# A change to a kernel

A Trainium2 kernel in Tile. Each change is traced through the code before it is run; then its result is given, and at the end why.

## The inputs

The reference program's inputs, by name, type and shape:

~~~text
x: float32 [16, 512, 512]
ctx_768: float32 [16, 120, 384]
g_xattn: float32 [1]
g_ffn: float32 [1]
L0_xattn_Wq: float32 [512, 512]
L0_xattn_bq: float32 [512]
L0_xattn_Wk: float32 [384, 512]
L0_xattn_bk: float32 [512]
L0_xattn_Wv: float32 [384, 512]
L0_xattn_bv: float32 [512]
L0_xattn_Wo: float32 [512, 512]
L0_xattn_bo: float32 [512]
L0_ffn_weight_q: int8 [512, 512]
L0_ffn_weight_scale: float32 [512]
L0_ffn_bias: float32 [512]
~~~

## The kernel

This version passes the check below.

~~~python
from contextlib import ExitStack
import concourse.bass as bass
import concourse.tile as tile
from concourse import mybir, bass_isa
from concourse.masks import make_identity
from concourse._compat import with_exitstack
FP = mybir.dt.float32
HP = mybir.dt.float16
I8 = mybir.dt.int8
I32 = mybir.dt.int32
AF = mybir.ActivationFunctionType
ALU = mybir.AluOpType
AX = mybir.AxisListType
PSUM = bass.MemoryType.PSUM
B, S, D, DC, KV = 16, 512, 512, 384, 120
NS = S // 128
NJ = 4
NG = 4
CQ = D // 128
CK = DC // 128
MAGIC = 12582912.0
PERIOD = 44.0
XBUFS = 5
QSBUFS = 4
XQ_SHARED = False
MSH = 2.0 ** -15
EXPMASK = 0x7F800000
@with_exitstack
def flamingo(ctx, tc, x, y, g_x, g_f, Wq, bq, Wk, bk, Wv, bv, Wo, bo, w8, wsc, fb, out):
    nc = tc.nc
    act, dve, pool, pe, sp = nc.scalar, nc.vector, nc.gpsimd, nc.tensor, nc.sync
    cp = ctx.enter_context(tc.tile_pool(name="const", bufs=1))
    xp = ctx.enter_context(tc.tile_pool(name="xp", bufs=XBUFS))
    fp = ctx.enter_context(tc.tile_pool(name="fp", bufs=2))
    ffp = ctx.enter_context(tc.tile_pool(name="ffp", bufs=4))
    hp = ctx.enter_context(tc.tile_pool(name="hp", bufs=1))
    qsp = ctx.enter_context(tc.tile_pool(name="qsp", bufs=QSBUFS))
    pp = ctx.enter_context(tc.tile_pool(name="pp", bufs=4))
    op = ctx.enter_context(tc.tile_pool(name="op", bufs=4))
    sm = ctx.enter_context(tc.tile_pool(name="sm", bufs=3))
    ps_s = ctx.enter_context(tc.tile_pool(name="ps_s", bufs=1, space=PSUM))
    ps_o = ctx.enter_context(tc.tile_pool(name="ps_o", bufs=1, space=PSUM))
    ps_g = ctx.enter_context(tc.tile_pool(name="ps_g", bufs=4, space=PSUM))
    x_v = x.rearrange("b (p s) d -> b p s d", s=NS)
    o_v = out.rearrange("b (p s) d -> b p s d", s=NS)
    xt = {}
    def load_x(b):
        xt[b] = xp.tile([128, NS, D], FP, tag="x", name=f"x{b}")
        sp.dma_start(out=xt[b], in_=x_v[b])
    load_x(0)
    wf_q = [pp.tile([128, 2, D], FP, tag="P", name=f"wfq{i}") for i in range(2)]
    for i in range(2):
        act.dma_start(out=wf_q[i], in_=Wq[256 * i : 256 * i + 256, :].rearrange("(c p) n -> p c n", p=128))
    bias3 = cp.tile([128, 3, NJ], FP)
    for i, v in enumerate((bq, bk, bv)):
        act.dma_start(out=bias3[:, i, :], in_=v.rearrange("(j p) -> p j", p=128))
    gates = cp.tile([128, 2], FP)
    act.dma_start(out=gates[:, 0:1], in_=g_x.partition_broadcast(128))
    act.dma_start(out=gates[:, 1:2], in_=g_f.partition_broadcast(128))
    tg = cp.tile([128, 2], FP)
    act.activation(tg, gates, AF.Tanh)
    mhalf = cp.tile([128, NS], FP)
    pool.memset(mhalf, -0.5)
    magic = cp.tile([128, 1], FP)
    pool.memset(magic, MAGIC)
    ident = cp.tile([128, 128], HP)
    make_identity(nc, ident)
    sel = cp.tile([KV, NG, 32], FP)
    pool.memset(sel, 0.0)
    for g in range(NG):
        pool.memset(sel[:, g].rearrange("p (a b) -> p a b", b=NG)[:, :, g : g + 1], 1.0)
    ks = [cp.tile([97, NG, NJ, KV], HP, name=f"ks{i}") for i in range(2)]
    kd = cp.tile([128, NJ, NG, KV], HP)
    pool.memset(kd, 0.0)
    yhl = cp.tile([128, 2, DC], HP)
    for i in range(2):
        pool.memset(ks[i][96:97], -(2.0 ** 15))
    pool.memset(yhl, 0.0)
    stat = cp.tile([128, 8], FP)
    sall = cp.tile([128, 8], FP)
    part = cp.tile([128, 8], FP)
    def amax(dst, src, ax):
        dve.tensor_reduce(dst, src, ax, ALU.max, apply_absolute_value=True)
    for i in range(2):
        amax(part[:, i : i + 1], wf_q[i], AX.XY)
    dve.tensor_tensor(stat[:, 0:1], part[:, 0:1], part[:, 1:2], ALU.max)
    amax(stat[:, 1:2], bias3[:, 0, :], AX.X)
    pool.partition_all_reduce(sall[:, 0:2], stat[:, 0:2], 128, bass_isa.ReduceOp.max)
    def pow2(dst, src):
        dve.tensor_scalar(dst, src, 1e-12, None, ALU.max)
        dve.tensor_single_scalar(dst.bitcast(I32), dst.bitcast(I32), EXPMASK, ALU.bitwise_and)
    tq = cp.tile([128, 1], FP)
    dve.scalar_tensor_tensor(tq, sall[:, 1:2], 1.0 / 512, sall[:, 0:1], ALU.mult, ALU.add)
    p_q = cp.tile([128, 1], FP)
    pow2(p_q, tq)
    s_q = cp.tile([128, 1], FP)
    dve.reciprocal(s_q, p_q)
    dve.tensor_scalar(s_q, s_q, 8.0, None, ALU.mult)
    bq4 = cp.tile([128, NJ], FP)
    dve.tensor_scalar(bq4, bias3[:, 0, :], s_q, 4.0, ALU.mult, ALU.mult)
    w_q = cp.tile([128, 2, CQ, D], HP)
    w_k = cp.tile([128, 2, CK, D], HP)
    w_v = cp.tile([128, 2, CK, D], HP)
    w_o = cp.tile([128, 2, CQ, D], HP)
    def split(wt, c0, n, src, s):
        act.activation(wt[:, 0, c0 : c0 + n, :], src, AF.Copy, scale=s)
        dve.scalar_tensor_tensor(
            wt[:, 1, c0 : c0 + n, :], src, s, wt[:, 0, c0 : c0 + n, :], ALU.mult, ALU.subtract
        )
    for i in range(2):
        split(w_q, 2 * i, 2, wf_q[i], s_q)
    y_f = y.rearrange("b k d -> (b k d)").rearrange("(p f) -> p f", p=128)
    NYF = B * KV * DC // 128
    yp = cp.tile([128, 6], FP)
    for i in range(6):
        yt = qsp.tile([128, NYF // 6], FP, tag="qs", name=f"ys{i}")
        sp.dma_start(out=yt, in_=y_f[:, i * (NYF // 6) : (i + 1) * (NYF // 6)])
        amax(yp[:, i : i + 1], yt, AX.X)
    amax(stat[:, 7:8], yp, AX.X)
    def load_k(w, nm):
        ts = [pp.tile([128, 2, D], FP, tag="P", name=f"wf{nm}{i}") for i in range(2)]
        act.dma_start(out=ts[0], in_=w[0:256, :].rearrange("(c p) n -> p c n", p=128))
        act.dma_start(out=ts[1][:, 0:1, :], in_=w[256:384, :].rearrange("(c p) n -> p c n", p=128))
        return ts
    wf_k = load_k(Wk, "k")
    wf_v = load_k(Wv, "v")
    for i, ts in ((2, wf_k), (4, wf_v)):
        amax(part[:, i : i + 1], ts[0], AX.XY)
        amax(part[:, i + 1 : i + 2], ts[1][:, 0, :], AX.X)
        dve.tensor_tensor(stat[:, i : i + 1], part[:, i : i + 1], part[:, i + 1 : i + 2], ALU.max)
    amax(stat[:, 3:4], bias3[:, 1, :], AX.X)
    amax(stat[:, 5:6], bias3[:, 2, :], AX.X)
    wf_o = [hp.tile([128, 2, D], FP, tag=t, name=f"wfo{i}") for i, t in enumerate(("oh", "ol"))]
    for j in range(NJ):
        for i in range(2):
            act.dma_start(
                out=wf_o[i][32 * j : 32 * j + 32],
                in_=Wo[128 * j + 64 * i : 128 * j + 64 * i + 64, :].rearrange("(g d) n -> d g n", d=32),
            )
    for i in range(2):
        amax(part[:, i : i + 1], wf_o[i], AX.XY)
    dve.tensor_tensor(stat[:, 6:7], part[:, 0:1], part[:, 1:2], ALU.max)
    pool.partition_all_reduce(sall[:, 2:8], stat[:, 2:8], 128, bass_isa.ReduceOp.max)
    pv = cp.tile([128, 6], FP)
    dve.tensor_scalar(pv[:, 0:1], sall[:, 2:3], 1e-12, None, ALU.max)
    dve.tensor_scalar(pv[:, 1:2], sall[:, 4:5], 1e-12, None, ALU.max)
    dve.tensor_scalar(pv[:, 2:4], sall[:, 6:8], 1e-12, None, ALU.max)
    ay = cp.tile([128, 1], FP)
    dve.tensor_scalar(ay, sall[:, 7:8], float(DC), None, ALU.mult)
    dve.scalar_tensor_tensor(pv[:, 4:5], sall[:, 2:3], ay, sall[:, 3:4], ALU.mult, ALU.add)
    dve.scalar_tensor_tensor(pv[:, 5:6], sall[:, 4:5], ay, sall[:, 5:6], ALU.mult, ALU.add)
    pow2(pv, pv)
    iv = cp.tile([128, 6], FP)
    dve.reciprocal(iv, pv)
    s8 = cp.tile([128, 4], FP)
    dve.tensor_scalar(s8, iv[:, 0:4], 8.0, None, ALU.mult)
    s_y = s8[:, 3:4]
    py64 = cp.tile([128, 1], FP)
    dve.tensor_scalar(py64, pv[:, 3:4], 1.0 / 64, None, ALU.mult)
    s_k = cp.tile([128, 1], FP)
    dve.tensor_scalar(s_k, iv[:, 4:5], 2.0 ** 9, None, ALU.mult)
    c_k = cp.tile([128, 1], FP)
    dve.scalar_tensor_tensor(c_k, pv[:, 0:1], py64, s_k, ALU.mult, ALU.mult)
    c_v = cp.tile([128, 1], FP)
    dve.tensor_tensor(c_v, pv[:, 1:2], py64, ALU.mult)
    bks = cp.tile([128, NJ], FP)
    dve.tensor_scalar(bks, bias3[:, 1, :], s_k, None, ALU.mult)
    s_o = cp.tile([128, 1], FP)
    dve.tensor_scalar(s_o, iv[:, 5:6], 2.0 ** 13, None, ALU.mult)
    c_o = cp.tile([128, 1], FP)
    dve.scalar_tensor_tensor(c_o, pv[:, 5:6], 2.0 ** -16, pv[:, 2:3], ALU.mult, ALU.mult)
    dve.tensor_tensor(c_o, c_o, tg[:, 0:1], ALU.mult)
    e_s = cp.tile([128, 1], FP)
    dve.scalar_tensor_tensor(e_s, pv[:, 4:5], (32.0 ** -0.5) / (32.0 * 512.0), p_q, ALU.mult, ALU.mult)
    split(w_k, 0, 2, wf_k[0], s8[:, 0:1])
    split(w_k, 2, 1, wf_k[1][:, 0:1, :], s8[:, 0:1])
    split(w_v, 0, 2, wf_v[0], s8[:, 1:2])
    split(w_v, 2, 1, wf_v[1][:, 0:1, :], s8[:, 1:2])
    for i in range(2):
        split(w_o, 2 * i, 2, wf_o[i], s8[:, 2:3])
    bvb = cp.tile([KV, D], FP)
    act.dma_start(out=bvb, in_=bv.partition_broadcast(KV))
    bob = cp.tile([128, D], FP)
    act.dma_start(out=bob, in_=bo.partition_broadcast(128))
    wsg = cp.tile([128, D], FP)
    act.dma_start(out=wsg, in_=wsc.partition_broadcast(128))
    fbb = cp.tile([128, D], FP)
    act.dma_start(out=fbb, in_=fb.partition_broadcast(128))
    dve.tensor_scalar(bob, bob, tg[:, 0:1], None, ALU.mult)
    dve.tensor_scalar(wsg, wsg, tg[:, 1:2], None, ALU.mult)
    dve.tensor_scalar(fbb, fbb, tg[:, 1:2], None, ALU.mult)
    w8t = pp.tile([128, CQ * D // 4], I32, tag="P", name="w8t")
    act.dma_start(out=w8t.rearrange("p (c n) -> p c n", c=CQ), in_=w8.rearrange("(c p) n -> p c n", p=128))
    w8h = pp.tile([128, CQ * D], HP, tag="P", name="w8h")
    pool.tensor_copy(w8h, w8t.bitcast(I8))
    w_f = cp.tile([128, CQ * CQ, 128], HP)
    sp.dma_start_transpose(w_f, w8h)
    w_fv = w_f.rearrange("p (o i) n -> p i o n", i=CQ)
    plan = []
    def at(t, f, *args):
        plan.append((t, len(plan), f, args))
    def rstd_of(mv, tagp):
        ve = sm.tile([128, NS], FP, tag=tagp + "ve", name="ve")
        pool.tensor_scalar(ve, mv[:, :, 1], 1e-5, None, ALU.add)
        r0 = sm.tile([128, NS], FP, tag=tagp + "r0", name="r0")
        pool.tensor_tensor(r0, ve, mhalf, ALU.pow)
        t = sm.tile([128, NS], FP, tag=tagp + "t", name="t")
        pool.tensor_tensor(t, r0, r0, ALU.mult)
        pool.tensor_tensor(t, t, ve, ALU.mult)
        pool.tensor_scalar(t, t, -0.5, 1.5, ALU.mult, ALU.add)
        return r0, t
    xT, V, QS, qhl, OT = {}, {}, {}, {}, {}
    def plan_A(b, T):
        box = {}
        def stats(s):
            if s == 0:
                box["st"] = sm.tile([128, NS, 6], FP, tag="st1", name="st1")
                box["mv"] = sm.tile([128, NS, 2], FP, tag="mv1", name="mv1")
            dve.bn_stats(box["st"][:, s, :], xt[b][:, s, :])
            dve.bn_aggr(box["mv"][:, s, :], box["st"][:, s, :])
        def scal1():
            box["rt"] = rstd_of(box["mv"], "a")
        def scal2():
            box["r4"] = sm.tile([128, NS], FP, tag="r4", name="r4")
            dve.scalar_tensor_tensor(box["r4"], box["rt"][0], 4.0, box["rt"][1], ALU.mult, ALU.mult)
        def norm(s):
            box["xf", s] = ffp.tile([128, D], FP, tag="f", name="xf")
            dve.tensor_scalar(
                box["xf", s], xt[b][:, s, :], box["mv"][:, s, 0:1], box["r4"][:, s : s + 1],
                ALU.subtract, ALU.mult,
            )
        def high(s):
            if s == 0:
                box["xh"] = hp.tile([128, NS, D], HP, tag="xh", name="xh")
            act.activation(box["xh"][:, s, :], box["xf", s], AF.Copy)
        def low(s):
            if s == 0:
                box["xl"] = hp.tile([128, NS, D], HP, tag="xl", name="xl")
            pool.tensor_tensor(box["xl"][:, s, :], box["xf", s], box["xh"][:, s, :], ALU.subtract)
        def addb(s):
            pool.tensor_tensor(xt[b][:, s, :], xt[b][:, s, :], bob, ALU.add)
        def tr(i):
            t = hp.tile([128, NS * CQ, 128], HP, tag=f"xT{i}", name=f"xT{i}")
            sp.dma_start_transpose(t, box[("xh", "xl")[i]].rearrange("p s d -> p (s d)"))
            xT[b, i] = t.rearrange("d (s c) p -> d c s p", c=CQ)
        if b:
            at(T - 66, load_x, b)
        for s in range(NS):
            at(T - 60 + s, stats, s)
        at(T - 55.9, scal1)
        at(T - 54.5, scal2)
        for s in range(NS):
            at(T - 54 + 2.5 * s, norm, s)
            at(T - 53.4 + 2.5 * s, high, s)
            at(T - 52.7 + 2.5 * s, low, s)
            at(T - 22 + 3 * s, addb, s)
        at(T - 44.5, tr, 0)
        at(T - 43.5, tr, 1)
    def plan_K(b, T):
        i = b % 2
        box = {}
        def ld():
            box["y"] = hp.tile([KV, DC], FP, tag="y", name="yt")
            sp.dma_start(out=box["y"], in_=y[b])
        def yhigh():
            act.activation(yhl[0:KV, 0, :], box["y"], AF.Copy, scale=s_y[0:KV])
        def ylow():
            dve.scalar_tensor_tensor(
                yhl[0:KV, 1, :], box["y"], s_y[0:KV], yhl[0:KV, 0, :], ALU.mult, ALU.subtract
            )
        def tr():
            box["yT"] = hp.tile([128, 2, CK, 128], HP, tag="yT", name="yT")
            sp.dma_start_transpose(
                box["yT"].rearrange("d h c p -> d (h c) p"), yhl.rearrange("p h d -> p (h d)")
            )
        def kproj():
            yT = box["yT"]
            pk = ps_g.tile([128, NJ, KV], FP, tag="g", name="pk")
            for j in range(NJ):
                n = 0
                for c in range(CK):
                    for (wi, yi) in ((0, 0), (0, 1), (1, 0)):
                        pe.matmul(
                            pk[:, j, :], w_k[:, wi, c, 128 * j : 128 * j + 128], yT[:, yi, c, 0:KV],
                            start=n == 0, stop=n == 3 * CK - 1,
                        )
                        n += 1
            box["pk"] = pk
        def kfull():
            box["kf"] = hp.tile([128, NJ, KV], FP, tag="kf", name="kf")
            dve.scalar_tensor_tensor(
                box["kf"], box["pk"], c_k, bks.unsqueeze(2).to_broadcast([128, NJ, KV]),
                ALU.mult, ALU.add,
            )
        def khigh():
            box["kh"] = hp.tile([128, NJ, KV], HP, tag="kh", name="kh")
            act.activation(box["kh"], box["kf"], AF.Copy)
        def klow():
            box["kl"] = hp.tile([128, NJ, KV], HP, tag="kl", name="kl")
            pool.tensor_tensor(box["kl"], box["kf"], box["kh"], ALU.subtract)
        def dkd(g):
            r = slice(32 * g, 32 * g + 32)
            sp.dma_start(out=kd[r, :, g, :], in_=box["kh"][r])
        def dks(g):
            r = slice(32 * g, 32 * g + 32)
            sp.dma_start(out=ks[i][0:32, g], in_=box["kh"][r])
            sp.dma_start(out=ks[i][32:64, g], in_=box["kh"][r])
            sp.dma_start(out=ks[i][64:96, g], in_=box["kl"][r])
        def vproj():
            yT = box["yT"]
            box["pv"] = pvv = ps_g.tile([KV, D], FP, tag="g", name="pvv")
            n = 0
            for c in range(CK):
                for (yi, wi) in ((0, 0), (0, 1), (1, 0)):
                    pe.matmul(
                        pvv, yT[:, yi, c, 0:KV], w_v[:, wi, c, :], start=n == 0, stop=n == 3 * CK - 1
                    )
                    n += 1
        def vfull():
            V[b] = fp.tile([KV, D], FP, tag="V", name="V")
            dve.scalar_tensor_tensor(V[b], box["pv"], c_v[0:KV], bvb, ALU.mult, ALU.add)
        at(T - 72, ld)
        at(T - 58, yhigh)
        at(T - 57, ylow)
        at(T - 56, tr)
        at(T - 52, kproj)
        at(T - 49.8, kfull)
        at(T - 49, khigh)
        at(T - 48.4, klow)
        for g in range(NG):
            at(T - 48.3 + 0.7 * g, dkd, g)
            at(T - 42 + 2 * g, dks, g)
        at(T - 14, vproj)
        at(T - 11.5, vfull)
    def plan_Q(b, T):
        box = {}
        def proj(j):
            box["p", j] = pq = ps_g.tile([128, S], FP, tag="g", name="pq")
            n = 0
            for c in range(CQ):
                for (wi, xi) in ((0, 0), (0, 1), (1, 0)):
                    pe.matmul(
                        pq.rearrange("p (s t) -> p s t", t=128),
                        w_q[:, wi, c, 128 * j : 128 * j + 128], xT[b, xi][:, c],
                        start=n == 0, stop=n == 3 * CQ - 1,
                    )
                    n += 1
        def high(j):
            if j == 0:
                qhl[b] = fp.tile([128, NJ, S], HP, tag="qh", name="qh")
            act.activation(qhl[b][:, j, :], box["p", j], AF.Identity, bias=bq4[:, j : j + 1])
        def low(j):
            if j == 0:
                box["ql"] = hp.tile([128, NJ, S], HP, tag="xl", name="ql")
            dve.scalar_tensor_tensor(
                box["ql"][:, j, :], box["p", j], bq4[:, j : j + 1], qhl[b][:, j, :],
                ALU.add, ALU.subtract,
            )
        def stack(g):
            t = qsp.tile([97, NJ, S], HP, tag="qs", name=f"qs{b}_{g}")
            QS[b, g] = t
            r = slice(32 * g, 32 * g + 32)
            sp.dma_start(out=t[0:32], in_=qhl[b][r])
            sp.dma_start(out=t[32:64], in_=box["ql"][r])
            sp.dma_start(out=t[64:96], in_=qhl[b][r])
        def mx(j, s):
            box["m", j, s] = pm = ps_g.tile([128, NG, KV], FP, tag="g", name="pm")
            pe.matmul(pm, qhl[b][:, j, 128 * s : 128 * s + 128], kd[:, j], start=True, stop=True)
        def red(j, s):
            if j == 0 and s == 0:
                box["M"] = sm.tile([128, NS, NG, NJ], FP, tag="M", name="M")
            dve.tensor_reduce(box["M"][:, s, :, j], box["m", j, s], AX.X, ALU.max)
        def mh():
            box["Mh"] = sm.tile([128, NS, NG * NJ], HP, tag="Mh", name="Mh")
            dve.tensor_scalar(box["Mh"], box["M"].rearrange("p s g j -> p s (g j)"), MSH, None, ALU.mult)
        def mt():
            box["pmt"] = pmt = ps_g.tile([16, S], FP, tag="g", name="pmt")
            for s in range(NS):
                pe.matmul(pmt[:, 128 * s : 128 * s + 128], box["Mh"][:, s, :], ident, start=True, stop=True)
        def me():
            box["mT"] = hp.tile([16, S], HP, tag="mT", name="mT")
            act.activation(box["mT"], box["pmt"], AF.Copy)
        def row(g):
            sp.dma_start(out=QS[b, g][96:97], in_=box["mT"][4 * g : 4 * g + 4, :])
        for j in range(NJ):
            t = T - 40 + 6.5 * j
            at(t, proj, j)
            at(t + 2.8, high, j)
            at(t + 3.5, low, j)
            for s in range(NS):
                at(t + 4 + 1.4 * s, mx, j, s)
                at(t + 4.4 + 1.4 * s, red, j, s)
        for g in range(NG):
            at(T - 16.3 + 2 * g, stack, g)
            at(T - 8.3 + 0.7 * g, row, g)
        at(T - 11.4, mh)
        at(T - 11.0, mt)
        at(T - 10.5, me)
    def plan_D(b, T):
        i = b % 2
        box = {}
        P = {}
        def sc(g, h):
            box["s", g, h] = pss = ps_s.tile([KV, 2, S], FP, tag="s", name="pss")
            for k in range(2):
                j = 2 * h + k
                pe.matmul(pss[:, k, :], ks[i][:, g, j, :], QS[b, g][:, j, :], start=True, stop=True)
        def ex(g, h):
            P[g, h] = pp.tile([KV, 2, S], FP, tag="P", name="P")
            act.activation(P[g, h], box["s", g, h], AF.Exp, scale=e_s[0:KV])
        def av(g):
            if g == 0:
                box["den"] = ps_o.tile([128, S], FP, tag="den", name="den")
            box["o"] = po = ps_o.tile([128, S], FP, tag="o", name="po")
            for j in range(NJ):
                r = slice(32 * j, 32 * j + 32)
                pe.matmul(po[r], V[b][:, 128 * j + 32 * g : 128 * j + 32 * g + 32],
                          P[g, j // 2][:, j % 2, :], start=True, stop=True, tile_position=(0, 32 * j))
            for j in range(NJ):
                r = slice(32 * j, 32 * j + 32)
                pe.matmul(box["den"][r], sel[:, g, :], P[g, j // 2][:, j % 2, :],
                          start=g == 0, stop=g == NG - 1, tile_position=(0, 32 * j))
        def ev(g):
            box["u", g] = op.tile([128, S], FP, tag="ou", name="ou")
            act.activation(box["u", g], box["o"], AF.Copy, scale=s_o)
        def rec():
            box["rc"] = hp.tile([128, S], FP, tag="rc", name="rc")
            dve.reciprocal(box["rc"], box["den"])
        def shuf(g):
            box["R", g] = ffp.tile([128, D], FP, tag="f", name="R")
            dve.stream_shuffle(box["R", g], box["rc"], [g] * 32)
        def mul(g):
            pool.tensor_tensor(box["u", g], box["u", g], box["R", g], ALU.mult)
        def high(g):
            if g == 0:
                OT[b, 0] = hp.tile([128, NG, S], HP, tag="oh", name="oh")
            act.activation(OT[b, 0][:, g, :], box["u", g], AF.Copy)
        def low(g):
            if g == 0:
                OT[b, 1] = hp.tile([128, NG, S], HP, tag="ol", name="ol")
            pool.tensor_tensor(OT[b, 1][:, g, :], box["u", g], OT[b, 0][:, g, :], ALU.subtract)
        for g in range(NG):
            for h in range(2):
                t = T + 5.5 * (2 * g + h)
                at(t, sc, g, h)
                at(t + 0.6, ex, g, h)
            at(T + 5.5 * (2 * g + 1) + 2.6, av, g)
            at(T + 5.5 * (2 * g + 1) + 4.7, ev, g)
            at(T + 46.8 + 2.0 * g, shuf, g)
            at(T + 47.5 + 2.5 * g, mul, g)
            at(T + 48.9 + 2.5 * g, high, g)
            at(T + 50.1 + 2.5 * g, low, g)
        at(T + 43.3, rec)
    def plan_W(b, T):
        box = {}
        def wo(s):
            box["w", s] = pw = ps_g.tile([128, D], FP, tag="g", name="pw")
            n = 0
            for g in range(NG):
                for (oi, wi) in ((0, 0), (0, 1), (1, 0)):
                    pe.matmul(pw, OT[b, oi][:, g, 128 * s : 128 * s + 128], w_o[:, wi, g, :],
                              start=n == 0, stop=n == 3 * NG - 1)
                    n += 1
        def res(s):
            x1 = xt[b][:, s, :]
            dve.scalar_tensor_tensor(x1, box["w", s], c_o, x1, ALU.mult, ALU.add)
            if s == 0:
                for k, n in (("st", 6), ("mv", 2)):
                    box[k] = sm.tile([128, NS, n], FP, tag=k + "2", name=k)
                for k in ("am", "nm"):
                    box[k] = sm.tile([128, NS], FP, tag=k, name=k)
            dve.bn_stats(box["st"][:, s, :], x1)
            dve.bn_aggr(box["mv"][:, s, :], box["st"][:, s, :])
        def neg(s):
            pool.tensor_scalar(box["nm"][:, s : s + 1], box["mv"][:, s, 0:1], -1.0, None, ALU.mult)
        def cen(s):
            if s == 0:
                box["xc"] = hp.tile([128, NS, D], FP, tag="xc", name="xc")
            act.activation(box["xc"][:, s, :], xt[b][:, s, :], AF.Identity, bias=box["nm"][:, s : s + 1])
        def mxa(s):
            amax(box["am"][:, s : s + 1], box["xc"][:, s, :], AX.X)
        def addb(s):
            pool.tensor_tensor(xt[b][:, s, :], xt[b][:, s, :], fbb, ALU.add)
        def scal1():
            r0, t = rstd_of(box["mv"], "w")
            box["r"] = sm.tile([128, NS], FP, tag="r2", name="r2")
            pool.tensor_tensor(box["r"], r0, t, ALU.mult)
        def scal2():
            a = sm.tile([128, NS], FP, tag="a2", name="a2")
            dve.tensor_tensor(a, box["am"], box["r"], ALU.mult)
            dve.tensor_scalar(a, a, 1e-6, None, ALU.max)
            box["xs"] = sm.tile([128, NS], FP, tag="xs", name="xs")
            pool.tensor_scalar(box["xs"], a, 1.0 / 127.0, None, ALU.mult)
            ra = sm.tile([128, NS], FP, tag="ra", name="ra")
            dve.reciprocal(ra, a)
            box["qs"] = sm.tile([128, NS], FP, tag="qsc", name="qsc")
            dve.scalar_tensor_tensor(box["qs"], ra, 127.0, box["r"], ALU.mult, ALU.mult)
        def quant(s):
            xc = box["xc"]
            act.activation(xc[:, s, :], xc[:, s, :], AF.Identity, bias=magic, scale=box["qs"][:, s : s + 1])
        def integ(s):
            if s == 0:
                box["q"] = hp.tile([128, NS, D], HP, tag="xT0" if XQ_SHARED else "xq", name="xq")
            dve.tensor_scalar(box["q"][:, s, :], box["xc"][:, s, :], MAGIC, None, ALU.subtract)
        def tr():
            box["T"] = hp.tile([128, NS * CQ, 128], HP, tag="xqT", name="xqT")
            sp.dma_start_transpose(box["T"], box["q"].rearrange("p s d -> p (s d)"))
        def ffn(s):
            box["f", s] = pf = ps_g.tile([128, D], FP, tag="g", name="pf")
            for c in range(CQ):
                pe.matmul(pf.rearrange("p (o n) -> p o n", n=128), box["T"][:, s * CQ + c, :],
                          w_fv[:, c], start=c == 0, stop=c == CQ - 1)
        def deq(s):
            box["t", s] = ffp.tile([128, D], FP, tag="f", name="t")
            dve.scalar_tensor_tensor(
                box["t", s], box["f", s], box["xs"][:, s : s + 1], wsg, ALU.mult, ALU.mult
            )
        def fin(s):
            pool.tensor_tensor(xt[b][:, s, :], xt[b][:, s, :], box["t", s], ALU.add)
        def store():
            sp.dma_start(out=o_v[b], in_=xt[b])
        for s in range(NS):
            t = T + 60 + 6.2 * s
            at(t, wo, s)
            at(t + 2.7, res, s)
            at(t + 4.1, neg, s)
            at(t + 4.3, cen, s)
            at(t + 5.0, mxa, s)
            at(T + 87 + 1.3 * s, addb, s)
            at(T + 86.7 + 0.9 * s, quant, s)
            at(T + 87.5 + 0.9 * s, integ, s)
            at(T + 95.5 + 4 * s, ffn, s)
            at(T + 96.6 + 4 * s, deq, s)
            at(T + 97.4 + 4 * s, fin, s)
        at(T + 83.2, scal1)
        at(T + 85.8, scal2)
        at(T + 91, tr)
        at(T + 111, store)
    for b in range(B):
        for p in (plan_A, plan_K, plan_Q, plan_D, plan_W):
            p(b, PERIOD * b)
    for _, _, f, args in sorted(plan, key=lambda p: p[:2]):
        f(*args)
_INS = [
    "x", "ctx_768", "g_xattn", "g_ffn", "L0_xattn_Wq", "L0_xattn_bq", "L0_xattn_Wk", "L0_xattn_bk",
    "L0_xattn_Wv", "L0_xattn_bv", "L0_xattn_Wo", "L0_xattn_bo", "L0_ffn_weight_q",
    "L0_ffn_weight_scale", "L0_ffn_bias",
]
def build(nc, args):
    with tile.TileContext(nc) as tc, tc.manual_schedule():
        flamingo(tc, *args)
def kernel(**inputs):
    import numpy as _np
    import concourse.bacc as _bacc
    from concourse.bass_utils import run_bass_kernel_spmd as _run
    nc = _bacc.Bacc("TRN2", target_bir_lowering=False, num_devices=1)
    arrays, args = {}, []
    for name in _INS:
        a = _np.ascontiguousarray(inputs[name])
        if a.dtype.itemsize == 1:
            a = a.view(_np.int32)
        arrays[f"in_{name}_dram"] = a
        args.append(
            nc.dram_tensor(f"in_{name}_dram", a.shape, mybir.dt.from_np(a.dtype), kind="ExternalInput").ap()
        )
    args.append(nc.dram_tensor("out_0_dram", (B, S, D), FP, kind="ExternalOutput").ap())
    build(nc, args)
    r = _run(nc, [arrays], core_ids=[0])
    return r.results[0]["out_0_dram"]
~~~

## The check

Each version is built for the chip and then run in the instruction-level simulator with its race detector on. The run must end, and the outputs must be finite and agree with the reference within bounds. A version can fail by a data race, a semaphore race, a deadlock, NaN or inf, wrong values, a read of memory that it has not written, or a refusal by the build. The simulator fills memory that was never written with NaN and refuses most reads of bytes that still belong to an earlier tile. Tile gives a tile its slot at its first write; tiles of one tag take their slots in the order in which the code first writes them, while other ready work may be reordered; a deadlock over slots is found when the kernel is built.

## Change 1, to the kernel above

~~~diff
--- before.py
+++ after.py
@@ -20,7 +20,8 @@
 CK = DC // 128
 MAGIC = 12582912.0
 PERIOD = 44.0
-XBUFS = 5
+PBUFS = 5
+XBUFS = 4
 QSBUFS = 4
 XQ_SHARED = False
 MSH = 2.0 ** -15
@@ -35,7 +36,7 @@
     ffp = ctx.enter_context(tc.tile_pool(name="ffp", bufs=4))
     hp = ctx.enter_context(tc.tile_pool(name="hp", bufs=1))
     qsp = ctx.enter_context(tc.tile_pool(name="qsp", bufs=QSBUFS))
-    pp = ctx.enter_context(tc.tile_pool(name="pp", bufs=4))
+    pp = ctx.enter_context(tc.tile_pool(name="pp", bufs=PBUFS))
     op = ctx.enter_context(tc.tile_pool(name="op", bufs=4))
     sm = ctx.enter_context(tc.tile_pool(name="sm", bufs=3))
     ps_s = ctx.enter_context(tc.tile_pool(name="ps_s", bufs=1, space=PSUM))
@@ -244,18 +245,18 @@
             sp.dma_start_transpose(t, box[("xh", "xl")[i]].rearrange("p s d -> p (s d)"))
             xT[b, i] = t.rearrange("d (s c) p -> d c s p", c=CQ)
         if b:
-            at(T - 66, load_x, b)
+            at(T - 54, load_x, b)
         for s in range(NS):
-            at(T - 60 + s, stats, s)
-        at(T - 55.9, scal1)
-        at(T - 54.5, scal2)
+            at(T - 47 + s, stats, s)
+        at(T - 42.9, scal1)
+        at(T - 41.5, scal2)
         for s in range(NS):
-            at(T - 54 + 2.5 * s, norm, s)
-            at(T - 53.4 + 2.5 * s, high, s)
-            at(T - 52.7 + 2.5 * s, low, s)
-            at(T - 22 + 3 * s, addb, s)
-        at(T - 44.5, tr, 0)
-        at(T - 43.5, tr, 1)
+            at(T - 41.4 + 2 * s, norm, s)
+            at(T - 40.9 + 2 * s, high, s)
+            at(T - 40.3 + 2 * s, low, s)
+            at(T - 12 + 3 * s, addb, s)
+        at(T - 33, tr, 0)
+        at(T - 32, tr, 1)
     def plan_K(b, T):
         i = b % 2
         box = {}
@@ -319,19 +320,19 @@
         def vfull():
             V[b] = fp.tile([KV, D], FP, tag="V", name="V")
             dve.scalar_tensor_tensor(V[b], box["pv"], c_v[0:KV], bvb, ALU.mult, ALU.add)
-        at(T - 72, ld)
-        at(T - 58, yhigh)
-        at(T - 57, ylow)
-        at(T - 56, tr)
-        at(T - 52, kproj)
-        at(T - 49.8, kfull)
-        at(T - 49, khigh)
-        at(T - 48.4, klow)
+        at(T - 60, ld)
+        at(T - 52, yhigh)
+        at(T - 51, ylow)
+        at(T - 50, tr)
+        at(T - 43.9, kproj)
+        at(T - 41.8, kfull)
+        at(T - 41, khigh)
+        at(T - 40.4, klow)
         for g in range(NG):
-            at(T - 48.3 + 0.7 * g, dkd, g)
-            at(T - 42 + 2 * g, dks, g)
-        at(T - 14, vproj)
-        at(T - 11.5, vfull)
+            at(T - 40 + 0.7 * g, dkd, g)
+            at(T - 30 + 2 * g, dks, g)
+        at(T + 0.1, vproj)
+        at(T + 2.2, vfull)
     def plan_Q(b, T):
         box = {}
         def proj(j):
@@ -383,19 +384,20 @@
         def row(g):
             sp.dma_start(out=QS[b, g][96:97], in_=box["mT"][4 * g : 4 * g + 4, :])
         for j in range(NJ):
-            t = T - 40 + 6.5 * j
+            t = T - 27 + 2.7 * j
             at(t, proj, j)
-            at(t + 2.8, high, j)
-            at(t + 3.5, low, j)
+            at(t + 2.7, high, j)
+            at(t + 3.4, low, j)
             for s in range(NS):
-                at(t + 4 + 1.4 * s, mx, j, s)
-                at(t + 4.4 + 1.4 * s, red, j, s)
+                n = NS * j + s
+                at(T - 23 + 1.1 * n, mx, j, s)
+                at(T - 22.6 + 1.1 * n, red, j, s)
         for g in range(NG):
-            at(T - 16.3 + 2 * g, stack, g)
-            at(T - 8.3 + 0.7 * g, row, g)
-        at(T - 11.4, mh)
-        at(T - 11.0, mt)
-        at(T - 10.5, me)
+            at(T - 14.5 + 2 * g, stack, g)
+            at(T - 4.2 + 0.7 * g, row, g)
+        at(T - 5.6, mh)
+        at(T - 5.4, mt)
+        at(T - 4.9, me)
     def plan_D(b, T):
         i = b % 2
         box = {}
@@ -441,16 +443,16 @@
             pool.tensor_tensor(OT[b, 1][:, g, :], box["u", g], OT[b, 0][:, g, :], ALU.subtract)
         for g in range(NG):
             for h in range(2):
-                t = T + 5.5 * (2 * g + h)
+                t = T + 3 + 1.8 * (2 * g + h)
                 at(t, sc, g, h)
                 at(t + 0.6, ex, g, h)
-            at(T + 5.5 * (2 * g + 1) + 2.6, av, g)
-            at(T + 5.5 * (2 * g + 1) + 4.7, ev, g)
-            at(T + 46.8 + 2.0 * g, shuf, g)
-            at(T + 47.5 + 2.5 * g, mul, g)
-            at(T + 48.9 + 2.5 * g, high, g)
-            at(T + 50.1 + 2.5 * g, low, g)
-        at(T + 43.3, rec)
+            at(t + 1.6, av, g)
+            at(t + 3.6, ev, g)
+            at(T + 22.5 + 0.7 * g, shuf, g)
+            at(T + 23.2 + 2.4 * g, mul, g)
+            at(T + 24.4 + 2.4 * g, high, g)
+            at(T + 25.7 + 2.4 * g, low, g)
+        at(T + 19, rec)
     def plan_W(b, T):
         box = {}
         def wo(s):
@@ -520,22 +522,22 @@
         def store():
             sp.dma_start(out=o_v[b], in_=xt[b])
         for s in range(NS):
-            t = T + 60 + 6.2 * s
+            t = T + 31 + 2.8 * s
             at(t, wo, s)
             at(t + 2.7, res, s)
             at(t + 4.1, neg, s)
             at(t + 4.3, cen, s)
             at(t + 5.0, mxa, s)
-            at(T + 87 + 1.3 * s, addb, s)
-            at(T + 86.7 + 0.9 * s, quant, s)
-            at(T + 87.5 + 0.9 * s, integ, s)
-            at(T + 95.5 + 4 * s, ffn, s)
-            at(T + 96.6 + 4 * s, deq, s)
-            at(T + 97.4 + 4 * s, fin, s)
-        at(T + 83.2, scal1)
-        at(T + 85.8, scal2)
-        at(T + 91, tr)
-        at(T + 111, store)
+            at(T + 49 + 1.3 * s, addb, s)
+            at(T + 47 + 0.8 * s, quant, s)
+            at(T + 47.8 + 0.8 * s, integ, s)
+            at(T + 71 + 1 * s, ffn, s)
+            at(T + 72 + 1 * s, deq, s)
+            at(T + 72.8 + 1.3 * s, fin, s)
+        at(T + 44.3, scal1)
+        at(T + 45.8, scal2)
+        at(T + 51, tr)
+        at(T + 80, store)
     for b in range(B):
         for p in (plan_A, plan_K, plan_Q, plan_D, plan_W):
             p(b, PERIOD * b)
~~~

### Trace

1. Hunks in order.
- Constants: `PBUFS = 5` is new and `XBUFS` goes 5 to 4; `pp` takes `bufs=PBUFS` (tag "P").
- `plan_A`: new times for load, stats, norm, high, low, addb and tr; tags x, f, xh, xl, xT0, xT1.
- `plan_K`: new times; tags y, yT, kf, kh, kl, V, one "g" bank each for pk and pvv, and `kd`, `ks`.
- `plan_Q`: projections 2.7 apart, maxima spread over 16 slots of 1.1; tags g, qh, xl (ql), qs, M, Mh, mT.
- `plan_D`: sc every 1.8, av and ev closer, rec at T+19, and shuf, mul, high, low from T+22.5; tags s, den, o, P, ou, rc, f, oh, ol.
- `plan_W`: wo from T+31 every 2.8, quant at T+47, ffn at T+71, store at T+80; tags g, xc, xq, xqT, f.
No instruction body, operand or shape changes.

2. Space. An x tile is 4·512·4 = 8192 B per partition and a P tile is 2·512·4 = 4096 B. The change gives back 8192 and takes 4096, so use falls by 4096 B. PSUM pools are untouched: ps_s 2 banks, ps_o 2, ps_g 4, which is 8. Closed.

3. x with four slots. Load is at T-54 and store at T+80. Batch b+4 loads at T+176-54 = T+122, after store b. At T+78, when b+3 loads, the live tiles are b, b+1, b+2 and b+3. Four slots suffice.

4. `plan_A` order. stats(3) is at T-44, scal1 at T-42.9, scal2 at T-41.5, norm(0) at T-41.4, high(0) at T-40.9, low(0) at T-40.3. The last low is at T-34.3, before tr at T-33 and T-32. proj(0) at T-27 reads xT after both. xl goes to ql at T-23.6, after tr(1). ql's last reader is stack(3) at T-8.5, and the next xl is at T+3.7. Closed.

5. yT has one slot. tr is at T-50, kproj at T-43.9, but vproj is now at T+0.1, while tr of b+1 comes at T-6. Does the new transpose wait on something behind it? It waits for vproj(b), which is on PE. PE work between T-6 and T+0.1 is mt(b) at T-5.4 and wo(3) of b-1 at T-4.6; neither needs an SP transfer queued behind tr(b+1). row(b) sits behind it on SP, but its reader sc(b) is at T+3, after vproj(b).

kproj(b+1) at 44(b+1)-43.9 nominally ties with vproj(b) at 44b+0.1. The double 43.9 lies slightly below 43.9 (44.0-43.9 gives 0.1000…0014), so kproj's exact time is never earlier. If rounding makes them equal, the lower plan index puts vproj(b) first. The transpose is late, but there is no cycle.

6. `plan_K` remainder. kh is written at T-41, read by dkd until T-37.9 and dks until T-24, and rewritten at T+3. `kd` is written from T-40 and read by mx from T-23 to T-6.5; the next write is at T+4. V is written at T+2.2 and av(0) reads it at T+6.4. Closed.

7. `plan_Q`. mx(j,0) is at T-23+4.4j and high(j) at T-24.3+2.7j, so each column is written before use. high(3) is at T-16.2 and low(3) at T-15.5, before stack(0) at T-14.5. red(15) at T-6.1 precedes mh at T-5.6, mt at T-5.4, me at T-4.9 and rows to T-2.1. sc(0,0) is at T+3. The qs slots are last read at T+15.6 and next written at T+29.5.

8. ps_g, four banks. The crowded stretch is T+17 to T+42. At T+25.4 (the fifth mx of b+1) pq2 is live until T+25.8 and pq3 until T+28.5; the two preceding pm tiles were reduced at T+23.6 and T+24.7, so two slots of the free pool are available. At T+28, pf1 follows deq(0) by plan index; pq3, pf1 and pm6 are live. At T+36.6, pw2 follows pw1's reader at T+36.5. At most four are live; no slot cycle appears.

9. Tag f, four slots. xf at T+2.6..8.6, R at T+22.5..24.6 read by mul at T+23.2, 25.6, 28, 30.4; t of b-1 at T+28, 29, 30, 31, each after the mul of the matching R. Closed.

10. `plan_D` first half. In `at(t + 1.6, av, g)` the t is the one of h=1, so av(g) is at T+6.4+3.6g, after ex(g,1) at T+5.4+3.6g. ev(g) at T+8.4+3.6g precedes av(g+1) at T+10+3.6g, so the single o bank is free. av(3) at T+17.2 precedes rec at T+19. P: av(0) at T+6.4 releases two before ex(1,0) at T+7.2.

11. `plan_D` second half against wo. high(g) at T+24.4+2.4g gives 24.4, 26.8, 29.2, 31.6. low(g) at T+25.7+2.4g gives 25.7, 28.1, 30.5, 32.9. wo(0) is at `t = T + 31 + 2.8 * s`, that is T+31. It executes `for g in range(NG)` with `OT[b, oi][:, g, 128 * s : 128 * s + 128]`, so g runs to 3 and oi over 0 and 1.

Who has written `OT[b, 0][:, 3, :]` and `OT[b, 1][:, 3, :]` by then? `f(*args)` runs in sorted time order: low(2) at 30.5, wo(0) at 31, high(3) at 31.6, low(3) at 32.9, wo(1) at 33.8. Nobody has written the g=3 quarter. The old times were low(3) at T+57.6 and wo(0) at T+60, in the right order.

12. Does dependency tracking repair this? Tile derives order from the accesses as traced. A read traced before its writer gets no wait on that writer; high(3) instead waits for wo(0) to finish reading. So the order is fixed, but the wrong way round: not a race. For b = 0 the tags oh and ol have one slot each in `hp`, previously held by `wf_o`. The tile OT[0,0] takes the slot at high(0), and its g=3 quarter (512 fp16, 1024 B per partition) still carries the earlier tile's bytes. wo(0) reads columns 0..127 of that quarter in both tiles. Later batches repeat it over the previous batch's bytes.

13. Could the build stop earlier? The added edges are wo(0) before high(3) and low(3). wo(0) needs only high and low 0..2, so no cycle forms. mul(3) at T+30.4 is independent.

14. `plan_W` rest. res(3) T+42.1, scal1 T+44.3, mxa(3) T+44.4, scal2 T+45.8, quant from T+47, integ(3) T+50.2, tr T+51, ffn T+71. xqT is rewritten at T+95, after ffn(3) at T+74. xc is rewritten at T+79.3. fin(3) at T+76.7 precedes the store. Closed.

15. Weighing. The yT overlap only delays. The read in step 11 is certain on every schedule, since the emitted order itself puts wo(0) before the writers of group 3, and it is met in batch 0. The forecast is that the build completes and the simulator refuses wo(0)'s read of the g=3 part of OT, before any wrong output could be compared.

Verdict before the run: it reads memory that it has not written, or goes out of bounds (chance of passing: 4 in 100).

### Result

The version read memory that it had not written, or went out of bounds.

~~~text
RuntimeError: Attempt to read data for sbuf tensor oh_790 (id: 131) accessed memory that's potentially conflicting with
  - wfo0_193 (line 134, id: 42)
~~~

## Trying a fix

Steps 11 and 12 found this fault: tile `oh_790` is OT[0,0], and the bytes it has not written still belong to `wfo0_193`. The repair must put high(3) and low(3) before T+31. Moving `wo` past T+32.9 instead would carry mxa(3) beyond scal2.

~~~diff
--- before.py
+++ after.py
@@ -450,7 +450,7 @@
             at(t + 3.6, ev, g)
             at(T + 22.5 + 0.7 * g, shuf, g)
-            at(T + 23.2 + 2.4 * g, mul, g)
-            at(T + 24.4 + 2.4 * g, high, g)
-            at(T + 25.7 + 2.4 * g, low, g)
+            at(T + 23.2 + 1.7 * g, mul, g)
+            at(T + 24.4 + 1.7 * g, high, g)
+            at(T + 25.7 + 1.7 * g, low, g)
         at(T + 19, rec)
     def plan_W(b, T):
~~~

high(3) moves to T+29.5 and low(3) to T+30.8, both before wo(0) at T+31, so all four quarters of both OT tiles are written. Each mul still follows its shuf, and the f slots are released no later than before. Space is unchanged. The remaining risk is a second fault in the tighter timetable, mainly the yT transpose that waits for vproj; the order there shows no cycle. Chance of passing: 84 in 100.

The patched version passed the check.

The patched version passes: `high` and `low` write all four groups before wo(0) is traced. That cures the fault and keeps the whole of change 1's timetable except three spacings; it was not run on a chip. "The repair must put high(3) and low(3) before T+31" is too strong. Later `wo` times would also do, and mxa(3) passes scal2 if the 2.8 spacing and scal2's T+45.8 both stay.

## Why change 1 failed

`plan` is run as `sorted(plan, key=lambda p: p[:2])`, so the time in each `at` sets the order in which accesses are traced, and that order must put each writer before its reader. Before the change, low(3) at T+57.6 against wo(0) at T+60 protected every group that wo loops over.

A chip would be harmed too (not run): in batch 0 the g=3 matmuls of wo(0) would multiply stale weight bytes, and in later batches the previous batch's group 3.

The trace in hindsight. The forecast was right. Steps 11 and 12 decided it, and both hold: the first gave the order of the writers and wo(0), the second named the earlier holder of the slots. Step 12's account of how tracking treats a read traced before its writer rests on builder behaviour that is not printed; the message fits it. The doubt in step 5, where the `yT` transpose of b+1 at T-6 is placed before vproj(b) at T+0.1, stands unchanged in the patched version, so that pass settles it under the check. The slot counts in steps 3, 8 and 9 also led to no deadlock: the failing version got as far as a data read.

To carry over. When the times in a hand-written schedule are compressed, compare each issue of a consumer with the last writer of every slice that this issue reads, here the last g of high and low against the first wo, and not just with the writer of the first slice.
